# Eight-head attention with projection, then a pooled non-local block, per image

A Trainium2 kernel in raw Bass, and a series of changes to it. Each change is traced through the code, then its result is given.

For each image and each group of four heads, `project[g]` forms q, k and v from fp16 high and low parts: the scalar and vector engines write q and k to `staged`, the scalar engine writes v to `V`, and sync-queue DMAs copy `staged` to `KS`, `QS2` and `q_dram`. `attend[g]` then runs 342 groups of up to three score units: the tensor engine fills a PSUM bank group, the scalar engine writes exponentials into the 24-unit ring `P`, and the tensor engine multiplies them by `V` into `both(c)`, one bank of `psOL` per 512-column chunk. The softmax denominators are summed by vector additions into `acc` and by gpsimd copies into `accD`; `sums_of_dma` and `sums_of_acc` reduce them in the same bank once `output_out` has emptied it. `arena` holds the projection buffers and the ring in the same bytes, and outside `general` counted semaphores order every reuse. A comparison written to `safe` tests a bound on the scores, which the exponentials take unshifted, against `LIMIT`; `general` is the second route through the attention, and `second_layer` finishes each image.

## The inputs

The reference program's inputs, by name, type and shape:

~~~text
x: float32 [2, 256, 64, 64]
L0_conv_w_qkv: float32 [768, 256]
L0_conv_w_proj: float32 [256, 256]
L1_conv_g_w: float32 [256, 256]
L1_conv_g_b: float32 [256]
L1_conv_theta_w: float32 [64, 64]
L1_conv_theta_b: float32 [64]
L1_conv_phi_w: float32 [64, 192]
L1_conv_phi_b: float32 [64]
L1_conv_W_w: float32 [256, 256]
L1_conv_W_b: float32 [256]
L1_conv_bn_gamma: float32 [256]
L1_conv_bn_beta: float32 [256]
L1_conv_bn_mean: float32 [256]
L1_conv_bn_var: float32 [256]
~~~

## The kernel

This version passes the check below. Parts that the changes do not touch are left out, as marked.

~~~python
from collections import namedtuple
from contextlib import ExitStack
import concourse.bass as bass
from concourse import mybir
ALU = mybir.AluOpType
ACT = mybir.ActivationFunctionType
AX = mybir.AxisListType
F32 = mybir.dt.float32
F16 = mybir.dt.float16
BF16 = mybir.dt.bfloat16
I32 = mybir.dt.int32
B, C, H, W = 2, 256, 64, 64
N = H * W
CT = C // 128
HEADS, D = 8, 32
G = 4
NG = HEADS // G
CH = 512
NC = N // CH
JT = N // 128
CM = C // 4
M = N // 4
MT = M // 128
LP = G * CH // 128
EPS = 1e-5
QS = 16.0
MW = 1024.0
MW1 = 256.0
SCORE1 = 1.0 / (QS * QS)
PS = 1024.0
WS = 256.0
YS = 1.0 / (QS * WS)
LIMIT = 60.0
SCORE = 1.0 / (QS * QS * float(D) ** 0.5)
GROUP = 3
RING = 24
SUM_D = [2, 6, 9, 13, 16, 20, 23, 27]
SUM_V = [j for j in range(JT) if j not in SUM_D]
ADDS = len(SUM_V) - 1
UNITS = NC * JT * G
GROUPS = -(-UNITS // GROUP)
def group_size(k):
    return min(GROUP, UNITS - k * GROUP)
def exps_through(c, j):
    return ((c * JT + j) * G + G - 1) // GROUP + 1
def adds_through(j):
    return max(1, sum(1 for t in SUM_V if t <= j) - 1)
def halves_by(k):
    if k == GROUPS - 1:
        return 2 * NC * JT
    halves = min(k * GROUP // 2, 2 * (min((k + 1) * GROUP, UNITS) // G))
    return halves - (halves % (2 * JT) in (1, 2 * JT - 1))
BY_DMA = [3, 4, 5, 6]
BY_PE = [c for c in range(NC) if c not in BY_DMA]
BUFFERS = range(4)
TERMS = [(0, 0), (0, 1), (1, 0)]
SIDES = [("g", c, k) for c in range(NC) for k in range(CT)] + [("gt", m, 0) for m in range(MT)]
SIDES.insert(16, ("turn", 0, 0))
TURNED = SIDES.index(("turn", 0, 0))
FIRST = 3
SIDES_AT = [[] for _ in range(JT)]
for _s in range(FIRST, len(SIDES)):
    SIDES_AT[(_s - FIRST) * (JT - 1) // (len(SIDES) - FIRST)].append(_s)
assert SUM_V[:2] == [0, 1] and RING % GROUP == 0 and RING % G == 0
Part = namedtuple("Part", "tensor tensor_end scalar vector vector_end gpsimd sync sems signals")
KB = 1024
def conv_seq(nc, x, wqkv, wproj, gw, tw, pw, ww, vectors, biases, out, r_dram, r1_dram):
    x_v = x.rearrange("b (t p) n -> b p t n", p=128)
    out_v = out.rearrange("b (t p) n -> b p t n", p=128)
    with ExitStack() as root:
        used = {}
        def unique(name):
            used[name] = used.get(name, 0) + 1
            return name if used[name] == 1 else f"{name}_{used[name]}"
        def sb(ctx, name, shape, dt=F32):
            return ctx.enter_context(nc.sbuf_tensor(unique(name), shape, dt))
        def sem(ctx, name):
            return ctx.enter_context(nc.semaphore(unique(name)))
        scores6 = root.enter_context(nc.psum_tensor("scores6", [128, 6 * CH], F32))
        bank = [scores6[:, i * 3 * CH:(i + 1) * 3 * CH] for i in range(2)]
        psOL = root.enter_context(nc.psum_tensor("psOL", [128, 2 * CH], F32))
        psO, psL = psOL[:, 0:CH], psOL[:, CH:2 * CH]
        def slot(i):
            return scores6[:, (i % 6) * CH:(i % 6 + 1) * CH]
        wq = [sb(root, f"wq_{n}", [128, CT, 3 * C], F16) for n in ("hi", "lo")]
        wp_sb = sb(root, "wp_sb", [128, CT, C])
        cw = [sb(root, f"cw_{n}", [128, CT, CM + CM + C], F16) for n in ("hi", "lo")]
        col = sb(root, "col", [128, CT, 8])
        tb_sb = sb(root, "tb_sb", [CM, 2])
# ... lines 90 to 93 left out
        X = sb(root, "X", [128, CT, N])
        O = sb(root, "O", [128, CT, N])
        heads = sb(root, "heads", [128, 128], BF16)
        worst = sb(root, "worst", [1, B * NG + 1])
        safe = sb(root, "safe", [1, 1], I32)
        L = sb(root, "L", [128, CH])
        Ls = sb(root, "Ls", [128, NG, NC, LP])
        bound = sb(root, "bound", [128, 4])
        arena = sb(root, "arena", [128, 32 * KB])
        def view(at, shape, dt=F32):
            size = 4 if dt == F32 else 2
            flat = arena[:, at // 4:(at + size * shape[0] * shape[1] * shape[2]) // 4]
            flat = flat if dt == F32 else flat.bitcast(dt)
            return flat.rearrange("p (a b c) -> p a b c", b=shape[1], c=shape[2])
        SECOND_AT = 48 * KB
        RING_AT = 56 * KB
        LATE = 82 * KB
        SUMS_AT = RING_AT + 2 * KB * RING
        KS = view(0, (1, G, N), F16)[:, 0]
        QS2 = [view(32 * KB + 4 * KB * k, (1, G, CH), F16)[:, 0] for k in range(2)]
        V = view(40 * KB, (1, JT, G * D))[:, 0]
        Xl = view(RING_AT, (1, CT, N), F16)[:, 0]
        sq = [view(RING_AT + 16 * KB + 2 * KB * k, (1, 2, CH), BF16)[:, 0] for k in range(2)]
        most = view(RING_AT + 20 * KB, (1, 2, CH), BF16)[:, 0]
        top = view(RING_AT + 22 * KB, (1, 1, CH), BF16)[:, 0, 0]
        staged = [view(RING_AT + 24 * KB + 4 * KB * k, (2, 2, CH), F16) for k in range(2)]
        Xh = view(RING_AT + 32 * KB, (1, CT, N), F16)[:, 0]
        P = view(RING_AT, (1, RING, CH))[:, 0]
        acc = [view(SUMS_AT + 8 * KB * k, (1, G, CH))[:, 0] for k in range(2)]
        accD = view(SUMS_AT + 16 * KB, (1, G, CH))[:, 0]
        wq32 = view(SUMS_AT, (1, CT, 3 * C))[:, 0]
        cw32 = view(SUMS_AT + 8 * KB, (1, CT, CM + CM + C))[:, 0]
        q_dram = nc.dram_tensor("q_parts", (2, 128, N), F16, kind="Internal").ap()
        tw_sb, pw_sb, gw_sb = cw32[:, 0, 0:CM], cw32[:, :, CM:2 * CM], cw32[:, :, 2 * CM:]
        s_wq = sem(root, "s_wq")
        s_wqs = sem(root, "s_wqs")
        s_w = sem(root, "s_w")
        s_zero = sem(root, "s_zero")
        s_sp = sem(root, "s_sp")
        s_id = sem(root, "s_id")
        s_hd = sem(root, "s_hd")
        s_cw = sem(root, "s_cw")
        s_sq0 = sem(root, "s_sq0")
        s_bn = sem(root, "s_bn")
# ... lines 138 to 146 left out
        LOADED = 16 * (len(loads) + len(small))
        SPREAD = 2 + 16 * 2 * G
        once = [s_wq, s_wqs, s_w, s_zero, s_sp, s_id, s_hd, s_cw, s_sq0, s_bn, s_clean, s_past] + s_x
        def load_x(sp, b, c):
            cs = slice(c * CH, (c + 1) * CH)
            sp.dma_start(X[:, :, cs], x_v[b, :, :, cs]).then_inc(s_x[c], 16)
        def end_phase(sems):
            with nc.Block() as block:
                @block.gpsimd
                def _(pool):
                    for s in sems[0::5]:
                        pool.sem_clear(s)
                @block.vector
                def _(dve):
                    for s in sems[1::5]:
                        dve.sem_clear(s)
                @block.scalar
                def _(act):
                    for s in sems[2::5]:
                        act.sem_clear(s)
                @block.tensor
                def _(pe):
                    for s in sems[3::5]:
                        pe.sem_clear(s)
                @block.sync
                def _(sp):
                    for s in sems[4::5]:
                        sp.sem_clear(s)
        def keep_busy(bank, times):
            for _ in range(times):
                nc.tensor.matmul(bank, wq[0][:, 0, 0:128], wq[0][:, 0, 0:CH], start=True, stop=True)
# ... lines 178 to 192 left out
        def gpsimd_setup(pool):
            nc.gpsimd.memset(ident[:], 0.0).then_inc(s_id, 1)
            pool.wait_ge(s_id, 1)
            nc.gpsimd.affine_select(out=ident[:], in_=ident[:], compare_op=ALU.not_equal, fill=1.0,
                                    base=0, pattern=[[-1, 128]], channel_multiplier=1).then_inc(s_id, 1)
# ... lines 198 to 210 left out
        def scalar_setup(act):
            act.wait_ge(s_wq, 16)
            nc.scalar.activation(wq[0][:], wq32, ACT.Copy, scale=WS).then_inc(s_wqs, 1)
        def scalar_weights(act):
            act.wait_ge(s_w, LOADED)
            nc.scalar.activation(cw[0][:], cw32, ACT.Copy, scale=WS).then_inc(s_cw, 1)
        def scalar_deviation(act):
            act.wait_ge(s_bn, 2)
            nc.scalar.activation(sA[:, :, 0], sA[:, :, 1], ACT.Sqrt).then_inc(s_sq0, 1)
# ... lines 220 to 231 left out
            dve.wait_ge(s_bn, 4)
            nc.vector.tensor_tensor(col[:, :, 7], col[:, :, 6], sA[:, :, 1], ALU.mult).then_inc(s_bn, 1)
            dve.wait_ge(s_bn, 5)
            nc.vector.tensor_tensor(sA[:, :, 2], col[:, :, 7], col[:, :, 3], ALU.add).then_inc(s_bn, 1)
            nc.vector.tensor_scalar(sA[:, :, 3], sA[:, :, 1], 1.0 / (PS * QS), None, ALU.mult).then_inc(s_bn, 1)
            dve.wait_ge(s_bn, 7)
        def projection(g):
            s_mm = sem(root, f"s_mm_{g}")
            s_ev = sem(root, f"s_ev_{g}")
            s_hi = sem(root, f"s_hi_{g}")
            s_xh = sem(root, f"s_xh_{g}")
            s_xl = sem(root, f"s_xl_{g}")
            s_sq = sem(root, f"s_sqr_{g}")
            s_nx = sem(root, f"s_nx_{g}")
            s_vm = sem(root, f"s_vm_{g}")
            s_ve = sem(root, f"s_ve_{g}")
            s_st = [sem(root, f"s_stacked{k}_{g}") for k in range(2)]
            def stacked(c):
                return 16 * (1 + 6 * G + (1 + 3 * G) * (c // 2))
            def both_units(c):
                return scores6[:, 3 * c % 6 * CH:(3 * c % 6 + 2) * CH].rearrange("p (k n) -> p k n", n=CH)
            def tensor(pe, between):
                def unit(c, k):
                    w = 3 * c + k
                    if w >= 6:
                        pe.wait_ge(s_ev, c - 1)
                    outs = slice(k * C + g * 128, k * C + (g + 1) * 128)
                    for n, (wp, xp) in enumerate(((0, Xh), (1, Xh), (0, Xl))):
                        if n == 0:
                            pe.wait_ge(s_xh, c + 1)
                        if n == 2 and c == 0 and k == 0 and between:
                            between(pe)
                        if n == 2:
                            pe.wait_ge(s_xl, c + 1)
                        for t in range(CT):
                            last = nc.tensor.matmul(slot(w), wq[wp][:, t, outs], xp[:, t, c * CH:(c + 1) * CH],
                                                    start=(n == 0 and t == 0), stop=(n == 2 and t == CT - 1))
                    last.then_inc(s_mm, 1)
                def value_unit(c):
                    if c >= 2:
                        pe.wait_ge(s_ve, c - 1)
                    for r in range(4):
                        js = slice((4 * c + r) * 128, (4 * c + r + 1) * 128)
                        for t in range(CT):
                            for n, (xp, wp) in enumerate(((Xh, 0), (Xh, 1), (Xl, 0))):
                                last = nc.tensor.matmul(
                                    slot(3 * c + 2)[:, r * 128:(r + 1) * 128], xp[:, t, js],
                                    wq[wp][:, t, 2 * C + g * 128:2 * C + (g + 1) * 128],
                                    start=(t == 0 and n == 0), stop=(t == CT - 1 and n == 2))
                    last.then_inc(s_vm, 1)
                if between:
                    keep_busy(slot(5), 4)
                for c in range(NC):
                    unit(c, 0)
                    unit(c, 1)
                    value_unit(c)
            def scalar(act, loaded, room, q_free):
                def high(c):
                    cs = slice(c * CH, (c + 1) * CH)
                    if loaded:
                        act.wait_ge(s_x[c], loaded)
                    nc.scalar.activation(Xh[:, :, cs], X[:, :, cs], ACT.Copy, scale=QS).then_inc(s_xh, 1)
# ... lines 294 to 296 left out
                for c in range(NC):
                    if c + 1 < NC:
                        high(c + 1)
                    act.wait_ge(s_mm, 2 * c + 2)
                    if c == 0 and q_free:
                        act.wait_ge(*q_free)
                    if c >= 2:
                        act.wait_ge(s_st[c % 2], stacked(c - 2))
                    nc.scalar.activation(staged[c % 2][:, :, 0, :], both_units(c), ACT.Copy, scale=1.0 / WS
                                         ).then_inc(s_hi, 1)
                    if c >= 2:
                        act.wait_ge(s_nx, max(1, c - 2))
                    act.wait_ge(s_hi, c + 1)
                    nc.scalar.activation(sq[c % 2], staged[c % 2][:, :, 0, :], ACT.Square).then_inc(s_sq, 1)
                    act.wait_ge(s_vm, c + 1)
                    nc.scalar.activation(V[:, 4 * c:4 * c + 4, :].rearrange("p j n -> p (j n)"), slot(3 * c + 2),
                                         ACT.Copy, scale=1.0 / (QS * WS)).then_inc(s_ve, 1)
            def vector(dve, between):
                def largest(c):
                    dve.wait_ge(s_sq, c + 1)
                    if c >= 2:
                        dve.wait_ge(s_nx, c - 1)
                    nc.vector.tensor_tensor(most, most if c >= 2 else sq[0], sq[c % 2], ALU.max).then_inc(s_nx, 1)
                def low(c):
                    cs = slice(c * CH, (c + 1) * CH)
# ... lines 322 to 327 left out
                for c in range(NC):
                    if c + 1 < NC:
                        low(c + 1)
                    dve.wait_ge(s_hi, c + 1)
                    nc.vector.scalar_tensor_tensor(out=staged[c % 2][:, :, 1, :], in0=both_units(c), scalar=1.0 / WS,
                                                   in1=staged[c % 2][:, :, 0, :], op0=ALU.mult, op1=ALU.subtract
                                                   ).then_inc(s_ev, 1)
                    if c >= 2:
                        largest(c - 1)
                largest(NC - 1)
                dve.wait_ge(s_nx, NC - 1)
                nc.vector.tensor_tensor(top, most[:, 0, :], most[:, 1, :], ALU.max).then_inc(s_nx, 1)
            def sync(sp):
                for c in range(NC):
                    cs = slice(c * CH, (c + 1) * CH)
                    sp.wait_ge(s_ev, c + 1)
                    for h in range(G):
                        heads_rows = slice(h * D, (h + 1) * D)
                        for r, part in enumerate((0, 0, 1)):
                            sp.dma_start(KS[r * D:(r + 1) * D, h, cs], staged[c % 2][heads_rows, 1, part, :]
                                         ).then_inc(s_st[c % 2], 16)
                        if c < 2:
                            for r, part in enumerate((0, 1, 0)):
                                sp.dma_start(QS2[c][r * D:(r + 1) * D, h, :], staged[c][heads_rows, 0, part, :]
                                             ).then_inc(s_st[c], 16)
                    sp.dma_start(q_dram[:, :, cs].rearrange("s p n -> p s n"), staged[c % 2][:, 0, :, :]
                                 ).then_inc(s_st[c % 2], 16)
            sems = [s_mm, s_ev, s_hi, s_xh, s_xl, s_sq, s_nx, s_vm, s_ve] + s_st
            signals = dict(ev=s_ev, ve=s_ve, nx=s_nx, st=s_st, stacked=stacked)
            return Part(tensor, None, scalar, vector, None, None, sync, sems, signals)
        def attention(g, ready_for, ahead):
            s_ev, s_ve, s_nx, s_st, stacked = (ready_for.signals[n] for n in ("ev", "ve", "nx", "st", "stacked"))
            s_dma = [sem(root, f"s_dma{k}_{g}") for k in range(2)]
            s_ready = sem(root, f"s_ready_{g}")
# ... lines 362 to 374 left out
            def both(c):
                return (psO, psL)[c % 2]
            def sums_of_acc(pe, c):
                pe.wait_ge(s_add, (c + 1) * ADDS)
                for h in range(G):
                    last = nc.tensor.matmul(both(c)[h * D:(h + 1) * D, :], ones[:], acc[c % 2][:, h, :],
                                            start=False, stop=True)
                last.then_inc(s_sum, 1)
            def sums_of_dma(pe, c):
                pe.wait_ge(s_o_free, c + 1)
                for k in range(2):
                    pe.wait_ge(s_dma[k], 16 * len(SUM_D) * (c + 1))
                for h in range(G):
                    last = nc.tensor.matmul(both(c)[h * D:(h + 1) * D, :], ones[:], accD[:, h, :],
                                            start=True, stop=False)
                last.then_inc(s_sum, 1)
            def tensor(pe, free):
                def scores(k):
                    for i in range(group_size(k)):
                        n, h = divmod(k * GROUP + i, G)
                        c, j = divmod(n, JT)
                        if h == 0 and c == 0 and j % 4 == 0:
                            pe.wait_ge(s_st[j // 4 % 2], stacked(j // 4))
                        if h == 0 and j == 0 and c == 1:
                            pe.wait_ge(s_st[1], stacked(1))
                        if h == 0 and j == 0 and c >= 2:
                            pe.wait_ge(s_q[c % 2], 48 * (c // 2))
                        for m in range(4):
# ... lines 403 to 406 left out
                def values(n, lo, hi):
                    c, j = divmod(n, JT)
                    if j == 0 and lo == 0 and c >= 2:
                        pe.wait_ge(s_l_free, c - 1)
                    if j == 0 and lo == 0 and c == 1:
                        pe.wait_ge(s_b, 3)
                    r = n * G % RING
# ... lines 414 to 422 left out
                pe.wait_ge(s_ve, NC - 1)
                scores(0)
                keep_busy(guard, 3)
                pe.wait_ge(s_ev, NC)
                pe.wait_ge(s_ve, NC)
                scores(1)
                for k in range(GROUPS):
                    pe.wait_ge(s_exp, k + 1)
                    if k + 2 < GROUPS:
                        scores(k + 2)
                    if k == 0:
                        pe.wait_ge(s_nx, NC)
                        nc.tensor.matmul(guard, heads[:], top, start=True, stop=True).then_inc(s_tr, 1)
                    if k == 2:
                        pe.wait_ge(s_b, 2)
                        pe.wait_ge(s_id, 2)
                        nc.tensor.transpose(guard[0:1, 0:128], bound[:, 2:3], ident[:, :]).then_inc(s_tr, 1)
                    for c in range(NC - 1):
                        if k == exps_through(c, JT - 1) + 2:
                            sums_of_dma(pe, c)
                        if k == exps_through(c, JT - 1) + 3:
                            sums_of_acc(pe, c)
                    at, end = halves_by(k - 1) if k else 0, halves_by(k)
                    while at < end:
                        n, odd = divmod(at, 2)
                        if odd or at + 1 == end:
                            values(n, odd * CH // 2, (odd + 1) * CH // 2)
                            at += 1
                        else:
                            values(n, 0, CH)
                            at += 2
            def tensor_end(pe):
                sums_of_dma(pe, NC - 1)
                sums_of_acc(pe, NC - 1)
            def slot_free(act, m):
                c, j = divmod(m, JT)
                act.wait_ge(s_pv, m + 1)
                if j in SUM_D:
                    for k in range(2):
                        act.wait_ge(s_dma[k], 16 * (c * len(SUM_D) + SUM_D.index(j) + 1))
                else:
                    act.wait_ge(s_add, c * ADDS + adds_through(j))
            def room(act):
                for m in range(NC * JT - RING // G, NC * JT - RING // G + 2):
                    slot_free(act, m)
            def scalar(act):
                for k in range(GROUPS):
                    u, size = k * GROUP, group_size(k)
                    act.wait_ge(s_ready, k + 1)
                    if u == 6:
                        act.wait_ge(s_nx, NC)
                    if u == 12:
                        for c in (NC - 2, NC - 1):
                            act.wait_ge(s_st[c % 2], stacked(c))
                    for m in range(u, u + size):
                        if m % G == 0 and m >= RING:
                            slot_free(act, (m - RING) // G)
                    nc.scalar.activation(P[:, u % RING:u % RING + size, :],
                                         bank[k % 2][:, 0:size * CH].rearrange("p (u n) -> p u n", n=CH),
                                         ACT.Exp, scale=SCORE).then_inc(s_exp, 1)
            def output_out(dve, c):
                dve.wait_ge(s_pv, (c + 1) * JT)
                nc.vector.tensor_copy(O[:, g, c * CH:(c + 1) * CH], both(c)).then_inc(s_o_free, 1)
            def sums_out(dve, c):
                dve.wait_ge(s_sum, (c + 1) * 2)
                if c:
                    dve.wait_ge(s_out, 16 * c)
                elif ahead:
                    dve.wait_ge(ahead.signals["out"], 16 * NC)
                nc.vector.tensor_copy(L[:], both(c)).then_inc(s_l_free, 1)
            def vector(dve, at, room):
                dve.wait_ge(s_tr, 1)
                nc.vector.tensor_reduce(bound[:, 0:1], guard, AX.X, ALU.max).then_inc(s_b, 1)
                dve.wait_ge(s_b, 1)
                nc.vector.tensor_tensor(bound[:, 2:3], bound[:, 0:1], bound[:, 0:1], ALU.mult).then_inc(s_b, 1)
                dve.wait_ge(s_tr, 2)
                nc.vector.tensor_reduce(worst[:, at:at + 1], guard[0:1, 0:128], AX.X, ALU.max).then_inc(s_b, 1)
                if room:
                    dve.wait_ge(*room)
                for c in range(NC):
                    for n in range(ADDS):
                        if n == 1 and c:
                            sums_out(dve, c - 1)
                        j = SUM_V[n + 1]
                        dve.wait_ge(s_exp, exps_through(c, j))
                        r = (c * JT + j) * G % RING
                        new = acc[c % 2]
                        if n == 0:
                            r0 = (c * JT + SUM_V[0]) * G % RING
                            old = P[:, r0:r0 + G, :]
                        else:
                            dve.wait_ge(s_add, c * ADDS + n)
                            old = new
                        if j == JT - 1:
                            nc.vector.tensor_tensor(new[:, 0:2, :], old[:, 0:2, :], P[:, r:r + 2, :], ALU.add)
                            output_out(dve, c)
                            nc.vector.tensor_tensor(new[:, 2:G, :], old[:, 2:G, :], P[:, r + 2:r + G, :], ALU.add
                                                    ).then_inc(s_add, 1)
                        else:
                            nc.vector.tensor_tensor(new, old, P[:, r:r + G, :], ALU.add).then_inc(s_add, 1)
                        if n == ADDS // 2 and c:
                            dve.wait_ge(s_out, 16 * c)
                            nc.vector.reciprocal(Ls[:, g, c - 1:c, :], Ls[:, g, c - 1:c, :]).then_inc(s_inv, 1)
            def vector_end(dve):
                sums_out(dve, NC - 1)
            def gpsimd(pool, clean):
                for c in range(NC):
                    if c == 2 and clean:
                        pool.wait_ge(s_out, 16)
                        clean(pool)
                    for i, j in enumerate(SUM_D):
                        for k in range(2):
                            r = (c * JT + j) * G % RING + 2 * k
                            src = P[:, r:r + 2, :].rearrange("p h n -> p (h n)")
                            dst = accD[:, 2 * k:2 * k + 2, :].rearrange("p h n -> p (h n)")
                            pool.wait_ge(s_exp, exps_through(c, j))
                            if i == 0:
                                if c:
                                    pool.wait_ge(s_sum, c * 2 - 1)
                                elif ahead:
                                    pool.wait_ge(ahead.signals["sum"], NC * 2 - 1)
                                nc.gpsimd.dma_start(dst, src).then_inc(s_dma[k], 16)
                            else:
# ... lines 546 to 550 left out
            def sync(sp, b, following=None):
                for c in range(NC):
                    if c == NC - 1:
                        sp.wait_ge(s_r, 16 * (NC - 1))
                    if c == NC - 1 and following:
                        sp.wait_ge(s_ready, GROUPS)
                        following(sp)
                    sp.wait_ge(s_l_free, c + 1)
                    sp.dma_start(Ls[:, g, c:c + 1, :], L[0:128:D, :]).then_inc(s_out, 16)
                    if c + 2 < NC:
                        cs = slice((c + 2) * CH, (c + 3) * CH)
                        sp.wait_ge(s_ready, exps_through(c, JT - 1))
                        sp.wait_ge(s_st[c % 2], stacked(c + 2))
                        for r, part in enumerate((0, 1, 0)):
                            sp.dma_start(QS2[c % 2][r * D:(r + 1) * D, :, :],
                                         q_dram[part, :, cs].rearrange("(h d) n -> d h n", d=D)
                                         ).then_inc(s_q[c % 2], 16)
                    if c < NC - 1:
                        sp.wait_ge(s_inv, c + 1)
                        sp.dma_start(r_dram[b, g * G:(g + 1) * G, c * CH:(c + 1) * CH], Ls[:, g, c:c + 1, :]
                                     ).then_inc(s_r, 16)
            sems = [s_ready, s_exp, s_pv, s_add, s_sum, s_o_free, s_l_free, s_out, s_inv, s_r, s_b, s_tr] + s_dma + s_q
            signals = dict(out=s_out, sum=s_sum, ready=s_ready, exp=s_exp, l_free=s_l_free, r=s_r, room=room)
            return Part(tensor, tensor_end, scalar, vector, vector_end, gpsimd, sync, sems, signals)
        def second_layer(behind, homes):
            R1 = view(0, (1, 1, N))[:, 0, 0]
            Rr = R1[0:64, :]
            Yh = view(16 * KB, (1, CT, N), F16)[:, 0]
            Yl = view(32 * KB, (1, CT, N), F16)[:, 0]
            Ph = view(16 * KB, (2, MT, CH), F16)
            Pl = view(32 * KB, (2, MT, CH), F16)
            P32 = O[:].rearrange("p t (m n) -> p t m n", n=CH)
            junk = view(SECOND_AT, (1, 2, M))[:, 0]
# ... lines 584 to 589 left out
            sumT = view(SECOND_AT + 28 * KB, (1, 1, 128))[0:JT, 0, 0]
            m16T = view(SECOND_AT + 28 * KB + 512, (1, 2, 128), F16)[0:JT // 2, 0]
            mx = view(SECOND_AT + 29 * KB, (1, 1, JT))[:, 0, 0]
            l1 = view(SECOND_AT + 29 * KB + 128, (1, 1, JT))[:, 0, 0]
            stat = view(SECOND_AT + 29 * KB + 256, (1, 2, JT))[:, 0]
            m16 = view(SECOND_AT + 29 * KB + 512, (1, 1, JT), F16)[:, 0, 0]
            TA = view(LATE, (1, 1, N), F16)[:, 0, 0]
            TB = view(LATE + 8 * KB, (1, 1, N), F16)[:, 0, 0]
            PA = view(LATE + 16 * KB, (1, 1, M), F16)[:, 0, 0]
            PB = view(LATE + 18 * KB, (1, 1, M), F16)[:, 0, 0]
# ... lines 600 to 646 left out
            ROWS = [0, 1, NC - 1, NC]
            q = CH // 4
            SZ = [3, 3, 2]
            NE = len(SZ)
            HALF = JT // 2
            def rows_of(c):
                return 0 if c < ROWS[1] else 1 if c < ROWS[2] else 2
            def two_banks(i):
                k = (i + 1) % 3
                return scores6[:, k * 2 * CH:(k + 1) * 2 * CH]
            def spread_to(c):
                return psOL if c else scores6[:, 4 * CH:6 * CH]
            def side_bank(s):
                return (psO, psL)[s % 2]
            def gpsimd(pool, b, clean):
                if b is not None:
                    pool.wait_ge(behind.signals["sum"], NC * 2)
                nc.gpsimd.memset(TB[CM:128, :].bitcast(F32), 0.0).then_inc(s_pad, 1)
                nc.gpsimd.memset(PB[CM:128, :].bitcast(F32), 0.0).then_inc(s_pad, 1)
# ... lines 666 to 680 left out
            def tensor(pe, b, between):
                def broadcast(c):
# ... lines 683 to 685 left out
                    if c == 1 and between:
                        pe.wait_ge(behind.signals["l_free"], NC)
                    for g in range(NG):
                        rows = slice(32 * g, 32 * g + G)
                        last = nc.tensor.matmul(spread_to(c)[:, g * CH:(g + 1) * CH], spread[rows, :],
                                                Rr[rows, c * CH:(c + 1) * CH], start=True, stop=True)
                    last.then_inc(s_bc, 1)
                def project(c, t):
                    u = CT * c + t
                    pe.wait_ge(s_norm, c + 1)
# ... lines 696 to 736 left out
                if between:
                    pe.wait_ge(behind.signals["exp"], GROUPS)
                broadcast(0)
                if between:
# ... lines 741 to 933 left out
                def largest(dst, src):
                    return nc.vector.tensor_reduce(
                        dst.rearrange("p (a b) -> p a b", b=W // 2),
                        src.rearrange("p (a u b v) -> p a b u v", u=2, v=2, b=W // 2), AX.XY, ALU.max)
                def phi_pool(c):
                    dve.wait_ge(s_tp, c + 1)
                    largest(keys[:, c % 2, :], slot(4 + c % 2)[CM:128, :]).then_inc(s_pool, 1)
                def phi(c):
                    dve.wait_ge(s_pool, c + 1)
                    nc.vector.tensor_scalar(ph[:, c * q:(c + 1) * q], keys[:, c % 2, :], YS, tb_sb[:, 1:2],
                                            ALU.mult, ALU.add).then_inc(s_ph, 1)
# ... lines 945 to 1046 left out
            def vector_end(dve):
                results(dve, NC - 1)
# ... lines 1049 to 1054 left out
            def sync(sp, b, dram, following):
                def rows(k):
                    cs = slice(ROWS[k] * CH, ROWS[k + 1] * CH)
                    for g in range(NG):
                        sp.dma_start(Rr[32 * g:32 * g + G, cs], r_dram[dram, g * G:(g + 1) * G, cs]).then_inc(s_rc[k], 16)
                if b is not None:
                    sp.wait_ge(behind.signals["l_free"], NC)
                for n in BUFFERS:
                    spread_rows(sp, dram, n)
                sp.wait_ge(s_rec, 1)
                for g in range(NG):
                    sp.dma_start(r_dram[dram, g * G:(g + 1) * G, N - CH:N], Ls[:, g, NC - 1, :]).then_inc(s_back, 16)
                sp.wait_ge(s_back, 16 * NG)
                rows(2)
                for n in range(len(BUFFERS), len(BY_DMA)):
                    sp.wait_ge(s_norm, BY_DMA[n - len(BUFFERS)] + 1)
                    spread_rows(sp, dram, n)
                sp.dma_start(ww_sb, ww.rearrange("(t p) o -> p t o", p=128)).then_inc(s_ww, 16)
                sp.wait_ge(s_ww, 16)
                sp.wait_ge(s_free, TURNED + 1)
                sp.dma_start(TB[CM:CM + 1, 0:N // 2], m16T[:, 0, :]).then_inc(s_row, 16)
                sp.wait_ge(s_t, 1)
                sp.dma_start(TB[CM:CM + 1, N // 2:N], m16T[:, 1, :]).then_inc(s_row, 16)
                sp.wait_ge(s_t, 2)
                sp.dma_start(r1_dram[dram, 0:1, :].rearrange("a (i n) -> (a i) n", n=128), sumT).then_inc(s_r1, 16)
                sp.wait_ge(s_r1, 16)
                sp.dma_start(R1, r1_dram[dram, 0:1, :].broadcast_to([128, N])).then_inc(s_r1, 16)
                sp.wait_ge(s_row, 32)
                for c in range(NC):
                    for t in range(CT):
                        sp.wait_ge(s_res, c * 2 + t + 1)
                        sp.dma_start(out_v[dram, :, t, c * CH:(c + 1) * CH], res[:, t, :]).then_inc(s_st, 16)
                    if following is not None:
                        load_x(sp, following, c)
                sp.wait_ge(s_st, 16 * (CT * NC + 1))
            def rows_ahead(sp, dram):
                for k in range(2):
                    cs = slice(ROWS[k] * CH, ROWS[k + 1] * CH)
                    for g in range(NG):
                        sp.dma_start(Rr[32 * g:32 * g + G, cs], r_dram[dram, g * G:(g + 1) * G, cs]).then_inc(s_rc[k], 16)
# ... lines 1095 to 1105 left out
        def clean_first(pool):
            for s in first_sems:
                pool.sem_clear(s)
            pool.sem_inc(s_clean, 1)
        def clean_second(pool):
            for s in layer1.sems:
                pool.sem_clear(s)
            pool.sem_inc(s_clean, 1)
        CLEAN = 2
        with nc.Block() as block:
            @block.tensor
            def _(pe):
                pe.wait_ge(s_hd, 2)
                pe.wait_ge(s_wqs, 2)
                for b in range(B):
                    if b:
                        pe.wait_ge(s_clean, CLEAN * b - 1)
                        pe.sem_inc(s_past, 1)
                    project[0].tensor(pe, None)
                    attend[0].tensor(pe, (layer1.signals["yf"], CT * NC + 2) if b else None)
                    project[1].tensor(pe, attend[0].tensor_end)
                    attend[1].tensor(pe, (attend[0].signals["l_free"], NC))
                    if b:
                        pe.wait_ge(s_clean, CLEAN * b)
# ... lines 1130 to 1132 left out
            def _(act):
                scalar_setup(act)
                for b in range(B):
                    if b:
                        act.wait_ge(s_clean, CLEAN * b - 1)
                        act.sem_inc(s_past, 1)
                    project[0].scalar(act, 16 * (b + 1), None, (layer1.signals["yf"], CT * NC + 2) if b else None)
                    if b == 0:
                        scalar_weights(act)
                    attend[0].scalar(act)
                    project[1].scalar(act, None, attend[0].signals["room"], None)
                    attend[1].scalar(act)
                    if b:
# ... lines 1146 to 1149 left out
            def _(dve):
                vector_setup(dve)
                for b in range(B):
                    if b:
                        dve.wait_ge(s_clean, CLEAN * b - 1)
                        dve.sem_inc(s_past, 1)
                    project[0].vector(dve, layer1.vector_end if b else None)
                    if b == 0:
                        vector_weights(dve)
                    attend[0].vector(dve, NG * b, (layer1.signals["st"], 16 * (CT * NC + 1)) if b else None)
                    project[1].vector(dve, attend[0].vector_end)
                    attend[1].vector(dve, NG * b + 1, None)
                    if b:
# ... lines 1163 to 1167 left out
                dve.wait_ge(s_bn, 8)
                nc.vector.tensor_scalar(safe[:], worst[:, B * NG:B * NG + 1], (LIMIT / SCORE) ** 2, None, ALU.is_le
                                        ).then_inc(s_bn, 1)
                dve.wait_ge(s_bn, 9)
# ... lines 1172 to 1179 left out
            def _(sp):
                sync_setup(sp)
                for b in range(B):
                    if b:
                        sp.wait_ge(s_clean, CLEAN * b - 1)
                        sp.sem_inc(s_past, 1)
                    project[0].sync(sp)
                    attend[0].sync(sp, b)
                    if b:
                        sp.wait_ge(s_clean, CLEAN * b)
                        sp.sem_inc(s_past, 1)
                    project[1].sync(sp)
                    attend[1].sync(sp, b, lambda sp: layer1.signals["rows"](sp, b))
                    layer1.sync(sp, b, b, b + 1 if b + 1 < B else None)
        end_phase(once + first_sems + layer1.sems)
        def general(b):
            with ExitStack():
                for g in range(NG):
                    with nc.Block() as block:
                        @block.tensor
                        def _(pe):
                            project[g].tensor(pe, None)
                        @block.scalar
                        def _(act):
                            project[g].scalar(act, 16 if g == 0 else None, None, None)
                        @block.vector
                        def _(dve):
                            project[g].vector(dve, None)
                        @block.sync
                        def _(sp):
                            if g == 0:
                                for c in range(NC):
                                    load_x(sp, b, c)
                            project[g].sync(sp)
                    end_phase(project[g].sems + s_x)
                    with ExitStack() as c2:
                        Qst = view(RING_AT, (1, 1, N), F16)[:, 0, 0]
                        Kst = view(RING_AT + 8 * KB, (1, 1, N), F16)[:, 0, 0]
                        Pg = view(RING_AT + 16 * KB, (1, 2, CH))[:, 0]
                        rec = view(RING_AT + 20 * KB, (1, 1, CH))[:, 0, 0]
                        mp = view(RING_AT + 22 * KB, (1, JT, 2))[:, 0]
                        mcol = view(RING_AT + 23 * KB, (1, 1, JT))[:, 0, 0]
                        mrow = view(RING_AT + 23 * KB + 128, (1, 1, 128), F16)[0:JT, 0, 0]
                        one = view(RING_AT + 23 * KB + 512, (1, 1, JT))[:, 0, 0]
                        s_st = sem(c2, "s_gst")
                        s_set = sem(c2, "s_gset")
                        s_s = sem(c2, "s_gs")
                        s_m = sem(c2, "s_gm")
                        s_t = sem(c2, "s_gt")
                        s_p = sem(c2, "s_gp")
                        s_o = sem(c2, "s_go")
                        s_rec = sem(c2, "s_grec")
                        for h in range(G):
# ... lines 1233 to 1235 left out
                                def _(pool):
                                    pool.sem_inc(s_m, 1)
# ... lines 1238 to 1268 left out
                                def _(act):
                                    act.wait_ge(s_t, 2)
                                    nc.scalar.mul(mrow[:, :], psL[0:JT, 0:128], -1.0 / MW).then_inc(s_t, 1)
# ... lines 1272 to 1285 left out
                                def _(pool):
                                    pool.sem_inc(s_t, 2)
                                    pool.sem_inc(s_p, 2)
# ... lines 1289 to 1323 left out
                with nc.Block() as block:
                    @block.tensor
                    def _(pe):
                        layer1.tensor(pe, None, None)
                    @block.scalar
                    def _(act):
                        layer1.scalar(act, None)
                    @block.vector
                    def _(dve):
                        layer1.vector(dve, None, None)
                        layer1.vector_end(dve)
                    @block.gpsimd
                    def _(pool):
                        layer1.gpsimd(pool, None, None)
                    @block.sync
                    def _(sp):
                        layer1.signals["rows"](sp, b)
                        for n in range(NG):
                            sp.dma_start(Ls[:, n, NC - 1, :], L[0:128:D, :]).then_inc(attend[n].signals["out"], 16)
                        layer1.sync(sp, None, b, None)
                end_phase(layer1.sems + [a.signals["out"] for a in attend])
# ... lines 1345 to 1348 left out
def kernel(**inputs):
# ... lines 1350 to 1352 left out
    from concourse.bass_utils import run_bass_kernel_spmd as _run
    def stacked(*names):
        return _np.stack([_np.asarray(inputs[f"L1_conv_{name}"]) for name in names], axis=1)
    weights = [_np.asarray(inputs[name]).T for name in (
# ... lines 1357 to 1361 left out
    for name, a in zip(("x", "w_qkv", "w_proj", "g_w", "theta_w", "phi_w", "W_w", "vectors", "biases"), laid_out):
        a = _np.ascontiguousarray(a)
        arrays[f"in_{name}"] = a
        args.append(nc.dram_tensor(f"in_{name}", a.shape, _mybir.dt.from_np(a.dtype), kind="ExternalInput").ap())
    args.append(nc.dram_tensor("out", (B, C, N), _mybir.dt.float32, kind="ExternalOutput").ap())
    args.append(nc.dram_tensor("att_inv", (B, HEADS, N), _mybir.dt.float32, kind="Internal").ap())
    args.append(nc.dram_tensor("pool_inv", (B, 1, N), _mybir.dt.float32, kind="Internal").ap())
# ... lines 1369 to 1372 left out
~~~

## The check

Each version is built for the chip and then run in the instruction-level simulator with its race detector on. The run must end, and the outputs must be finite and agree with the reference within bounds. A version can fail by a data race (a PSUM bank conflict among them), a semaphore race, a deadlock, NaN or inf, wrong values, a read of memory that it has not written, or a refusal by the build. The simulator fills memory that was never written with NaN and refuses most reads of bytes that still belong to an earlier tile.

## Change 1, to the kernel above

~~~diff
--- before.py
+++ after.py
@@ -438,9 +438,9 @@
                         pe.wait_ge(s_id, 2)
                         nc.tensor.transpose(guard[0:1, 0:128], bound[:, 2:3], ident[:, :]).then_inc(s_tr, 1)
                     for c in range(NC - 1):
-                        if k == exps_through(c, JT - 1) + 2:
+                        if k == exps_through(c, JT - 1) + 3:
                             sums_of_dma(pe, c)
-                        if k == exps_through(c, JT - 1) + 3:
+                        if k == exps_through(c, JT - 1) + 6:
                             sums_of_acc(pe, c)
                     at, end = halves_by(k - 1) if k else 0, halves_by(k)
                     while at < end:
@@ -501,7 +501,7 @@
                     dve.wait_ge(*room)
                 for c in range(NC):
                     for n in range(ADDS):
-                        if n == 1 and c:
+                        if n == 5 and c:
                             sums_out(dve, c - 1)
                         j = SUM_V[n + 1]
                         dve.wait_ge(s_exp, exps_through(c, j))
~~~

The change moves `sums_of_dma` and `sums_of_acc` to later groups of the tensor loop and the vector engine's `sums_out` from addition 1 to addition 5 of the next chunk. Two things are to be checked: whether every `s_exp` count reached before `sums_of_acc` needs only additions issued ahead of `sums_out`, and whether the `accD` copies waiting on `s_sum` free ring slots without a circular wait.

For `c` = 0, `exps_through(c, JT - 1)` is E = 43, so `sums_of_acc` stands at `k` = 49, behind a wait for 50 exponential groups, units 0 to 149. The newest tile started there is 37, and `slot_free` asks for tile 31: `s_pv` 32 and `s_add` 23. For any `c`, with x = 128(c+1), the last unit is 3E + 20, not above x + 22, so the newest tile is the sixth of chunk c+1 and the slot it takes is the last of chunk `c`. Those `(c + 1) * ADDS` additions, and five more, are issued ahead of `sums_out(dve, c)`.

`sums_of_dma(pe, 0)` at `k` = 46 needs `s_o_free` 1 and eight copies per `s_dma`; `halves_by(43)` is 64, so tile 31's values are already issued. It gives `s_sum` 1, which releases the copy of tile 34. That slot is wanted by tile 40, unit 160, in group 53. The addition `n` = 4 waits for 54 groups, and `s_sum` 2 comes from `k` = 49. Every wait points back to earlier work, so no circle forms.

Verdict: it passes the check.

Result: the version passed the check.

## Change 2, on top of change 1

~~~diff
--- before.py
+++ after.py
@@ -438,9 +438,9 @@
                         pe.wait_ge(s_id, 2)
                         nc.tensor.transpose(guard[0:1, 0:128], bound[:, 2:3], ident[:, :]).then_inc(s_tr, 1)
                     for c in range(NC - 1):
+                        if k == exps_through(c, JT - 1) + 2:
+                            sums_of_dma(pe, c)
                         if k == exps_through(c, JT - 1) + 3:
-                            sums_of_dma(pe, c)
-                        if k == exps_through(c, JT - 1) + 6:
                             sums_of_acc(pe, c)
                     at, end = halves_by(k - 1) if k else 0, halves_by(k)
                     while at < end:
~~~

The change moves `sums_of_dma` and `sums_of_acc` back to two and three groups past a chunk's last exponential, leaving `sums_out` at addition 5. Two things are to be checked: whether the `s_add` count awaited by `sums_of_acc` is reachable while the tensor engine stands there, and whether `both(c)` keeps its sums until `sums_out` copies them, with `values` held by `s_l_free`.

For `c` = 0, E is 43: `sums_of_dma` stands at `k` = 45 and `sums_of_acc` at `k` = 46, where it waits for `s_add` 23. The tensor engine has then seen 47 groups. The last addition of chunk 0 needs 43 of them, and `output_out` inside it needs `s_pv` 32; `halves_by(43)` is 64, so tile 31's values are issued already. For a later chunk, the vector engine meets `sums_out(dve, c - 1)` at its sixth addition, and the `s_sum` count 2c for that was given three groups past chunk c-1's last exponential. The awaited `s_add` is therefore reachable.

The bank `both(0)` is used again by chunk 2. `halves_by(86)` is 128 and `halves_by(87)` is 130, so the first `values` of chunk 2 comes at `k` = 87 and waits for `s_l_free` 1. `sums_out(dve, 0)` gives that count after additions 0 to 4 of chunk 1, which need `exps_through(1, 7)` = 54 groups, and after `s_sum` 2 from `k` = 46. Chunk 1's values go to the other bank, so the sums stay intact until copied.

Verdict: it passes the check.

Result: the version passed the check.

## Change 3, to the kernel above

~~~diff
--- before.py
+++ after.py
@@ -48,8 +48,7 @@
 def halves_by(k):
     if k == GROUPS - 1:
         return 2 * NC * JT
-    halves = min(k * GROUP // 2, 2 * (min((k + 1) * GROUP, UNITS) // G))
-    return halves - (halves % (2 * JT) in (1, 2 * JT - 1))
+    return min(k * GROUP // 2, 2 * (min((k + 1) * GROUP, UNITS) // G))
 BY_DMA = [3, 4, 5, 6]
 BY_PE = [c for c in range(NC) if c not in BY_DMA]
 BUFFERS = range(4)
@@ -469,8 +468,6 @@
                 for k in range(GROUPS):
                     u, size = k * GROUP, group_size(k)
                     act.wait_ge(s_ready, k + 1)
-                    if u == 6:
-                        act.wait_ge(s_nx, NC)
                     if u == 12:
                         for c in (NC - 2, NC - 1):
                             act.wait_ge(s_st[c % 2], stacked(c))
~~~

The change drops the correction in `halves_by` that avoids certain odd counts, and removes the scalar engine's wait on `s_nx` at `u == 6`. Two things are to be checked: whether accumulation in `both(c)` stays complete when a chunk's first or last tile is split into halves, and whether `largest` has finished reading `sq` before the exponentials write `P` over it.

`halves_by(42)` becomes min(63, 64) = 63 and `halves_by(86)` becomes min(129, 130) = 129. Tile 31, the last of chunk 0, is cut between `k` = 42 and 43, and tile 64, the first of chunk 2, between 86 and 87. That divides the closing or opening tile of an accumulation in one bank; whether this harms the sums depends on the flags that `values` sets, in lines left out. It comes forty groups after the fault below.

A ring unit is 2 KB, so the exponential at `u` = 6 writes `P[:, 6:9]`, bytes 12 KB to 18 KB past `RING_AT`; unit 8 lies on `sq[0]`. The last reader of `sq[0]` is `largest(6)`, which gives `s_nx` 6.

The vector engine issues it right after the `scalar_tensor_tensor` that brings `s_ev` to 8. The tensor engine waits for `s_ev` 8 before `scores(1)`, and its own `pe.wait_ge(s_nx, NC)` at `k == 0` follows `scores(2)`. The scalar engine's highest earlier wait is `s_nx` 5, at `c` = 7. With only `act.wait_ge(s_ready, k + 1)` left, the write can land while `largest(6)` still reads.

Verdict: it fails with a data race.

Result: the version failed with a data race.

~~~text
RaceCondition: Single-core race (core 0)
WRITE(arena) without proper synchronization with prior op READ(arena) which is DVE instruction #32, but this WRITE is only synchronized with DVE instructions through #31.
Prior Instruction I-34214 : DVE TensorTensor wait:S[s_nx_0]>=5 out=[dt.bfloat16@arena_set+38912:[[65536, 128], [1, 1024]]] in=[dt.bfloat16@arena_set+38912:[[65536, 128], [1, 1024]], dt.bfloat16@arena_set+36864:[[65536, 128], [1, 1024]]] op=AluOpType.max  update:S[s_nx_0]++1
Current Instruction I-28410 : ACT Activation wait:S[s_ready_0]>=3 out=[dt.float32@arena_set+17408:[[32768, 128], [1, 1536]]] in=[dt.float32@scores6_set:[[3072, 128], [1, 1536]], 0, 0.0006905339660024878, 0] func=ActivationFunctionType.Exp  update:S[s_exp_0]++1
~~~

## Change 4, on top of change 1

~~~diff
--- before.py
+++ after.py
@@ -53,7 +53,6 @@
 BY_DMA = [3, 4, 5, 6]
 BY_PE = [c for c in range(NC) if c not in BY_DMA]
 BUFFERS = range(4)
-TERMS = [(0, 0), (0, 1), (1, 0)]
 SIDES = [("g", c, k) for c in range(NC) for k in range(CT)] + [("gt", m, 0) for m in range(MT)]
 SIDES.insert(16, ("turn", 0, 0))
 TURNED = SIDES.index(("turn", 0, 0))
@@ -113,10 +112,10 @@
         QS2 = [view(32 * KB + 4 * KB * k, (1, G, CH), F16)[:, 0] for k in range(2)]
         V = view(40 * KB, (1, JT, G * D))[:, 0]
         Xl = view(RING_AT, (1, CT, N), F16)[:, 0]
-        sq = [view(RING_AT + 16 * KB + 2 * KB * k, (1, 2, CH), BF16)[:, 0] for k in range(2)]
-        most = view(RING_AT + 20 * KB, (1, 2, CH), BF16)[:, 0]
-        top = view(RING_AT + 22 * KB, (1, 1, CH), BF16)[:, 0, 0]
-        staged = [view(RING_AT + 24 * KB + 4 * KB * k, (2, 2, CH), F16) for k in range(2)]
+        staged = [view(RING_AT + 16 * KB + 4 * KB * k, (2, 2, CH), F16) for k in range(2)]
+        sq = [view(RING_AT + 24 * KB + 2 * KB * k, (1, 2, CH), BF16)[:, 0] for k in range(2)]
+        most = view(RING_AT + 28 * KB, (1, 2, CH), BF16)[:, 0]
+        top = view(RING_AT + 30 * KB, (1, 1, CH), BF16)[:, 0, 0]
         Xh = view(RING_AT + 32 * KB, (1, CT, N), F16)[:, 0]
         P = view(RING_AT, (1, RING, CH))[:, 0]
         acc = [view(SUMS_AT + 8 * KB * k, (1, G, CH))[:, 0] for k in range(2)]
@@ -1211,6 +1210,8 @@
                                 for c in range(NC):
                                     load_x(sp, b, c)
                             project[g].sync(sp)
+                            for c in (NC - 2, NC - 1):
+                                sp.wait_ge(project[g].signals["st"][c % 2], project[g].signals["stacked"](c))
                     end_phase(project[g].sems + s_x)
                     with ExitStack() as c2:
                         Qst = view(RING_AT, (1, 1, N), F16)[:, 0, 0]
~~~

The change swaps the arena places of `staged` and of `sq`, `most` and `top`, adds waits on `s_st` after `project[g].sync` in `general`, and deletes `TERMS`. Two things are to be checked: whether `top` has been read before the exponentials write its new place in `P`, and whether the DMAs reading `staged` have finished before the exponentials write its new place.

`top` now starts 30 KB past `RING_AT`, which is ring unit 15, written by the exponential at `u` = 15, group 5. Its reader is the `heads` matmul at `k == 0`. Group 5 waits for `s_ready` 6, which belongs to `scores(5)`, issued at `k` = 3. The Trainium skill's page "TensorE: Matmul & The Clock Gate" says matmuls complete in program order, so `top` has been read.

`staged[0]` now starts at 16 KB, and its q half, `staged[0][:, 0, :, :]`, fills 16 KB to 18 KB: ring unit 8. The exponential at `u` = 6 writes units 6 to 8. Its waits are `s_ready` 3 and `s_nx` 8; the `s_st` waits stand at `u == 12`, two groups later.

Chunk 6 puts 13 DMAs on `s_st[0]`, raising it from 816 to 1024, and the last copies that q half to `q_dram`. The scalar engine's highest wait on this semaphore was `stacked(4)` = 816, and `scores(0)` to `scores(2)` wait only for `stacked(0)` = 400. `s_nx` counts vector reads, not DMAs, so the exponential can overwrite the source of that copy.

Verdict: it fails with a data race.

Result: the version failed with a data race.

~~~text
RaceCondition: Single-core race (core 0)
WRITE(arena) without proper synchronization with prior op READ(arena) that updates s_stacked0_0 to 1024, but this WRITE only waited on s_stacked0_0 >= 816. The prior op is SDMA packets on HWDGE queue of SP (qSPDynamicHW) engines 0,1,2,3,4,5,6,7,8,9,10,11,12,13,14,15 (#138 on engine 0).
Prior Instruction I-39709 :  SP DMACopy out=[dt.float16@q_parts_set+3072:[[4096, 128], [524288, 2], [1, 512]]] in=[dt.float16@arena_set+36864:[[65536, 128], [512, 2], [1, 512]]] queue=qSPDynamicHW mode=Copy oob_is_err=True cce_op=AluOpType.bypass single_packet=False ant_dge_precooked=True  update:S[s_stacked0_0]+=16
[cut]
~~~

## Change 5, to the kernel above

~~~diff
--- before.py
+++ after.py
@@ -247,7 +247,7 @@
             s_ve = sem(root, f"s_ve_{g}")
             s_st = [sem(root, f"s_stacked{k}_{g}") for k in range(2)]
             def stacked(c):
-                return 16 * (1 + 6 * G + (1 + 3 * G) * (c // 2))
+                return 16 * (7 + 4 * (c // 2))
             def both_units(c):
                 return scores6[:, 3 * c % 6 * CH:(3 * c % 6 + 2) * CH].rearrange("p (k n) -> p k n", n=CH)
             def tensor(pe, between):
~~~

The change replaces the formula in `stacked` with one that counts seven DMAs for the first chunk on each semaphore and four for each later one. Two things are to be checked: whether the new counts match the DMAs that `sync` issues on `s_st`, and whether each wait on `stacked` still covers every copy into `KS` and `QS2` and every read of `staged`.

In `sync`, the loop `for h in range(G)` issues three `KS` copies per head, and for `c < 2` three `QS2` copies as well; one `q_dram` copy follows. Chunk 0 thus puts 25 DMAs on `s_st[0]`, raising it to 400, and each of chunks 2, 4 and 6 adds 13. The new formula gives `stacked(0)` = 112, seven DMAs, and 64 for each later chunk on the same semaphore, where 208 are added. The counts do not match.

The first wait to meet this is the scalar engine's at `c` = 2, `act.wait_ge(s_st[c % 2], stacked(c - 2))`, ahead of its write to `staged[0][:, :, 0, :]`. Up to 25 DMAs reading `staged[0]` share that semaphore. The Trainium skill's page "DMA: Bandwidth & Descriptors" says completion is not in issue order, so 112 may be made up by different sets of these increments.

The wait therefore proves no particular copy finished, and any of the 25 can still be reading `staged[0]` as it is overwritten. The tensor engine's waits in `scores` leave `KS` and `QS2` rows uncovered in the same way.

Verdict: it fails with a semaphore race.

Result: the version failed with a semaphore race.

~~~text
SemaphoreRace: Activation (I-28189) waits for semaphore $129 s_stacked0_0 >= 112, which can be met by SP (I-39589) (incremented it to 16), SP (I-39590) (incremented it to 32), SP (I-39591) (incremented it to 48), SP (I-39592) (incremented it to 64), SP (I-39593) (incremented it to 80), SP (I-39594) (incremented it to 96), SP (I-39595) (incremented it to 112) and also by SP (I-39593) (incremented it to 80), SP (I-39594) (incremented it to 96), SP (I-39595) (incremented it to 112), SP (I-39596) (incremented it to 128), SP (I-39597) (incremented it to 144), SP (I-39598) (incremented it to 160), SP (I-39599) (incremented it to 176): on hardware the wait may pass after either.
~~~
